# A change to a kernel

A Trainium2 kernel in Tile for eight cores. Each change is traced through the code before it is run; then its result is given, and at the end why.

## The inputs

From the reference program:

~~~python
kernel_name = 'mk_recurrent_d1_jaxref_r8_78caa7'
~~~

The reference program's inputs, by name, type and shape, before any split over the cores:

~~~text
L0_attn_hidden_states: bfloat16 [2, 1024, 512]
L0_attn_in_proj_w: bfloat16 [10304, 512]
L0_attn_conv_weight: bfloat16 [6144, 4]
L0_attn_conv_bias: bfloat16 [6144]
L0_attn_dt_bias: bfloat16 [64]
L0_attn_A_log: bfloat16 [64]
L0_attn_D: bfloat16 [64]
L0_attn_norm_weight: bfloat16 [4096]
L0_attn_out_proj_w: bfloat16 [512, 4096]
L0_ffn_lora_A: bfloat16 [8, 16, 512]
L0_ffn_lora_B: bfloat16 [8, 512, 16]
L0_ffn_W: bfloat16 [512, 512]
L0_ffn_bias: bfloat16 [512]
L0_ffn_lora_weights: bfloat16 [8]
~~~

## The kernel

This version passes the check below.

~~~python
from contextlib import ExitStack
import concourse.bass as bass
from concourse import mybir
from concourse.kernels.custom_comms.mesh import tile_mesh_einops_device
dt = mybir.dt
ALU = mybir.AluOpType
AF = mybir.ActivationFunctionType
BF = dt.bfloat16
F32 = dt.float32
ALL = ("core_a", "core_b", "hbm")
RG = [list(range(8))]
B, L, DM = 2, 1024, 512
NBLK, CPB, Q = 4, 4, 128
LOG_FLOOR = -87.0
NEG = -30000.0
def input_shard_spec():
    return {
        "L0_attn_dt_bias": (ALL,),
        "L0_attn_A_log": (ALL,),
        "L0_attn_D": (ALL,),
        "L0_attn_norm_weight": (ALL,),
        "L0_attn_out_proj_w": (None, ALL),
        "L0_ffn_lora_B": (None, ALL, None),
        "L0_ffn_W": (ALL, None),
        "L0_ffn_bias": (ALL,),
    }
def kernel(tc, ins, outs):
    nc = tc.nc
    V, S, G, T = nc.vector, nc.scalar, nc.gpsimd, nc.tensor
    X = ins["L0_attn_hidden_states"]
    W = ins["L0_attn_in_proj_w"]
    CW, CB_ = ins["L0_attn_conv_weight"], ins["L0_attn_conv_bias"]
    out = outs[0]
    pid = nc.partition_id()
    ET = mybir.EngineType
    with ExitStack() as es:
        cp = es.enter_context(tc.sbuf_pool(name="const", bufs=1))
        wp = es.enter_context(tc.sbuf_pool(name="work", bufs=2))
        kp = es.enter_context(tc.sbuf_pool(name="chunk", bufs=3))
        pmm = es.enter_context(tc.psum_pool(name="pmm", bufs=4))
        psm = es.enter_context(tc.psum_pool(name="psm", bufs=1))
        pa = es.enter_context(tc.psum_pool(name="pa", bufs=2))
        pto = es.enter_context(tc.psum_pool(name="pto", bufs=1))
        xs = [cp.tile([128, CPB, DM], BF, name=f"xs{n}") for n in range(NBLK)]
        xT = [cp.tile([128, CPB * 4, Q], BF, name=f"xT{n}") for n in range(NBLK)]
        wT = {nm: cp.tile([128, 4, r], BF, name=f"wT{nm}") for nm, r in (("c", 128), ("b", 128), ("x", 512), ("z", 512))}
        hb = cp.tile([128, 6, 2, 3 + L], BF, name="hb")
        Gt = cp.tile([128, 16, 128], BF, name="Gt")
        R = cp.tile([128, 8, CPB, 128], BF, name="R")
        ones = cp.tile([128, 128], BF, name="ones")
        mh = cp.tile([128, 4], F32, name="mh")
        eps = cp.tile([128, 1], F32, name="eps")
        sq = cp.tile([128, 512], BF, name="sq")
        w0 = cp.tile([128, 4], F32, name="w0")
        ident = cp.tile([128, 128], BF, name="ident")
        triu = cp.tile([128, 128], BF, name="triu")
        tril = cp.tile([128, 128], BF, name="tril")
        diag = cp.tile([128, 4, 3, 128], BF, name="diag")
        diagBC = cp.tile([128, 2, 4, 128], BF, name="diagBC")
        gm = cp.tile([128, 63], BF, name="gm")
        wdf = cp.tile([128, 4, 72], BF, name="wdf")
        Aneg = cp.tile([128, 8], F32, name="Aneg")
        woT = cp.tile([128, 4, DM], BF, name="woT")
        xcol = cp.tile([128, 16, 64], BF, name="xcol")
        Sst = [cp.tile([128, 512], BF, name=f"Sst{i}") for i in range(2)]
        blk = [dict() for _ in range(NBLK)]
        ck = [dict() for _ in range(16)]
        def load_x(n, c0, c1, eng):
            b, hf = divmod(n, 2)
            eng.dma_start(out=xs[n][:, c0:c1],
                          in_=X[b, hf * 512 + c0 * 128:hf * 512 + c1 * 128, :].rearrange("(c p) d -> p c d", p=128))
        def load_wT(nm, off, rows):
            nc.sync.dma_start_transpose(wT[nm][:], W[bass.ds(pid * rows + off, rows), :])
        def small(name, shape, src, eng):
            t = cp.tile(shape, BF, name=name)
            eng.dma_start(out=t[:], in_=src)
            return t
        bc128 = lambda k, w: ins[k][:].unsqueeze(0).broadcast_to([128, w])
        def pool_diag():
            for bk in range(4):
                G.tensor_tensor(out=diag[:, bk], in0=ident[:].unsqueeze(1).broadcast_to([128, 3, 128]),
                                in1=cwx[:, bk, 1:4].unsqueeze(2).broadcast_to([128, 3, 128]), op=ALU.mult)
            for i, w in enumerate((cwB, cwC)):
                G.tensor_tensor(out=diagBC[:, i], in0=ident[:].unsqueeze(1).broadcast_to([128, 4, 128]),
                                in1=w[:].unsqueeze(2).broadcast_to([128, 4, 128]), op=ALU.mult)
        def pool_mask():
            G.affine_select(out=gm[:], in_=ones[:, 0:63], compare_op=ALU.is_ge, fill=0.0, base=-2,
                            pattern=[[-2, 63]], channel_multiplier=1)
            for cmp, fill, base, pat, cm in (
                    (ALU.is_ge, 0.0, 0, [[0, 8], [1, 128]], -2),
                    (ALU.is_ge, 0.0, 1, [[0, 8], [-1, 128]], 2),
                    (ALU.not_equal, 1.0, -64, [[-1, 8], [0, 128]], 1),
                    (ALU.not_equal, 1.0, -72, [[-1, 8], [0, 128]], 1)):
                G.affine_select(out=R[:, :, 0, :], in_=R[:, :, 0, :], compare_op=cmp, fill=fill, base=base, pattern=pat, channel_multiplier=cm)
        prep = {}
        def prep_small_weights():
            prep["lbT"] = lbT = cp.tile([128, 64], BF, name="lbT")
            pl = psm.tile([128, 512], BF, name="psm")
            T.transpose(pl[:, 0:64], lbs[:].rearrange("o n r -> o (n r)"), ident[0:64, 0:64])
            S.activation(out=lbT[:], in_=pl[:, 0:64], func=AF.Copy, scale=2.0)
        def prep_wdf():
            lbT = prep["lbT"]
            pw = pmm.tile([128, 512], F32, name="pmm")
            pwv = pw[:, 0:288].rearrange("p (k o) -> p k o", k=4)
            for k in range(4):
                ks = slice(k * 128, (k + 1) * 128)
                T.matmul(pwv[:, k, 8:72], lhsT=wf_n[:, ks], rhs=ident[0:64, 0:64], start=True, stop=False)
                T.matmul(pwv[:, k, 8:72], lhsT=la_n[:, ks], rhs=lbT[:], start=False, stop=True)
                T.matmul(pwv[:, k, 0:8], lhsT=wdt_n[:, ks], rhs=ident[0:8, 0:8], start=True, stop=True)
            S.copy(out=wdf[:], in_=pwv)
        def ln_stats(n, cs, mid=None):
            w = len(cs)
            st = wp.tile([128, w, 6], F32, name=f"st{w}")
            mv = wp.tile([128, w, 2], F32, name=f"mv{w}")
            rs = wp.tile([128, w], F32, name=f"rs{w}")
            for i, c in enumerate(cs):
                V.bn_stats(out=st[:, i], in_=xs[n][:, c])
                if mid and i in mid:
                    mid[i]()
            for i, c in enumerate(cs):
                V.bn_aggr(out=mv[:, i], in_=st[:, i])
            if n < 2:
                S.activation(out=rs[:], in_=mv[:, :, 1], func=AF.Ln, bias=eps[:])
                S.activation(out=rs[:], in_=rs[:], func=AF.Exp, scale=-0.5)
            else:
                V.tensor_scalar(out=rs[:], in0=mv[:, :, 1], scalar1=1e-5, scalar2=None, op0=ALU.add)
                G.tensor_tensor(out=rs[:], in0=rs[:], in1=mh[:, 0:w], op=ALU.pow)
            return n, cs, mv, rs
        def ln_norm(n, cs, mv, rs, only):
            for i, c in enumerate(cs):
                if i in only:
                    V.tensor_scalar(out=xs[n][:, c], in0=xs[n][:, c], scalar1=mv[:, i, 0:1], scalar2=rs[:, i:i + 1],
                                    op0=ALU.subtract, op1=ALU.mult)
        def ln_apply(n, cs, mv, rs, split=False):
            if split:
                for h in ((0, 1), (2, 3)):
                    ln_norm(n, cs, mv, rs, h)
                    nc.sync.dma_start_transpose(xT[n][:, h[0] * 4:h[0] * 4 + 8],
                                                xs[n][:, h[0]:h[0] + 2].rearrange("p c d -> p (c d)"))
                return
            ln_norm(n, cs, mv, rs, range(4))
            c0, c1 = cs[0], cs[-1] + 1
            nc.sync.dma_start_transpose(xT[n][:, c0 * 4:c1 * 4], xs[n][:, c0:c1].rearrange("p c d -> p (c d)"))
        def xTk(n, k):
            return xT[n][:].rearrange("p (c k) t -> p c k t", k=4)[:, :, k, :]
        def dtffn(n, later=False):
            d = blk[n]
            if n == 3:
                d["v"] = None
            else:
                d["v"] = cp.tile([128, 8 if n == 2 else CPB, 8], F32, name=f"dtv{n}")
            vt = blk[min(n, 2)]["v"]
            v0 = CPB if n == 3 else 0
            d["fpre"] = cp.tile([128, CPB, 64], F32, name=f"fpre{n}")
            p = psm.tile([128, 512], F32, name="psm")
            pv = p[:, 0:288].rearrange("p (c o) -> p c o", c=CPB)
            for c in range(CPB):
                for k in range(4):
                    T.matmul(pv[:, c, :], lhsT=xT[n][:, c * 4 + k, :], rhs=wdf[:, k, :], start=(k == 0), stop=(k == 3))
            V.tensor_tensor(out=vt[:, v0:v0 + CPB], in0=pv[:, :, 0:8],
                            in1=dtb[:].unsqueeze(1).broadcast_to([128, CPB, 8]), op=ALU.add)
            def fpre():
                V.tensor_tensor(out=d["fpre"][:], in0=pv[:, :, 8:72],
                                in1=fb[:].unsqueeze(1).broadcast_to([128, CPB, 64]), op=ALU.add)
            if later:
                return fpre
            fpre()
        def nle():
            S.preload_act_table_set("natural_log_exp_and_others")
        nch = lambda n: 8 if n == 2 else CPB
        def D_neg(n):
            d = blk[n]
            d["na"] = na = cp.tile([128, nch(n), 8], F32, name=f"dtna{n}")
            V.scalar_tensor_tensor(out=na[:], in0=d["v"][:], scalar=-1.0, in1=d["v"][:], op0=ALU.mult, op1=ALU.min)
        def D_sp(n):
            na = blk[n]["na"]
            S.activation(out=na[:], in_=na[:], func=AF.Exp)
            S.activation(out=na[:], in_=na[:], func=AF.Ln, bias=1.0)
        def D_chain(n, mid=()):
            d = blk[n]
            w = nch(n)
            mk = lambda nm, t=F32: cp.tile([128, w, 8], t, name=f"{nm}{n}")
            v, na = d["v"], d["na"]
            for f in mid:
                f()
            d["dt"] = dtp = mk("dtp")
            V.scalar_tensor_tensor(out=dtp[:], in0=v[:], scalar=0.0, in1=na[:], op0=ALU.max, op1=ALU.add)
            da = mk("da")
            V.scalar_tensor_tensor(out=da[:], in0=dtp[:], scalar=-1.0, in1=Aneg[:].unsqueeze(1).broadcast_to([128, w, 8]),
                                   op0=ALU.mult, op1=ALU.mult)
            V.tensor_scalar(out=da[:], in0=da[:], scalar1=LOG_FLOOR, scalar2=None, op0=ALU.max)
            d["dah"] = dah = cp.tile([128, 2, w, 8], BF, name=f"dah{n}")
            V.tensor_copy(out=dah[:, 0], in_=da[:])
            V.tensor_tensor(out=dah[:, 1], in0=da[:], in1=dah[:, 0], op=ALU.subtract)
            d["ldt"] = ldt = mk("ldt")
            V.tensor_scalar(out=ldt[:], in0=dtp[:], scalar1=1e-18, scalar2=None, op0=ALU.max)
        def D_ldt(n):
            S.activation(out=blk[n]["ldt"][:], in_=blk[n]["ldt"][:], func=AF.Ln)
        def D_cums(n, later=False):
            d = blk[n]
            p = psm.tile([128, 512], F32, name="psm")
            dah = d["dah"]
            w = nch(n)
            W8 = w * 8
            for i, m in enumerate((triu, tril, ones)):
                for j in range(2):
                    T.matmul(p[:, i * W8:(i + 1) * W8], lhsT=m[:], rhs=dah[:, j].rearrange("p c h -> p (c h)"),
                             start=(j == 0), stop=(j == 1))
            cv = p[:, 0:W8].rearrange("p (c h) -> p c h", c=w)
            gs = Gt[:, n * CPB:n * CPB + w]
            q = d["ldt"]
            V.scalar_tensor_tensor(out=q[:], in0=cv, scalar=-1.0, in1=q[:], op0=ALU.mult, op1=ALU.add)
            V.tensor_scalar(out=gs[:, :, 96:104], in0=cv, scalar1=-1.0, scalar2=None, op0=ALU.mult)
            V.scalar_tensor_tensor(out=gs[:, :, 104:112], in0=cv, scalar=-1.0, in1=gs[:, :, 96:104],
                                   op0=ALU.mult, op1=ALU.subtract)
            V.tensor_copy(out=gs[:, :, 64:72], in_=q[:])
            V.tensor_tensor(out=gs[:, :, 72:80], in0=q[:], in1=gs[:, :, 64:72], op=ALU.subtract)
            ewd = cp.tile([128, 3, w, 8], F32, name=f"ewd{n}")
            S.activation(out=ewd[:].rearrange("p a c h -> p (a c h)"), in_=p[:, 0:3 * W8], func=AF.Exp)
            wdt = cp.tile([128, w, 8], BF, name=f"wdt{n}")
            dec = cp.tile([128, w, 8], BF, name=f"dec{n}")
            def post():
                V.tensor_tensor(out=wdt[:], in0=ewd[:, 1], in1=d["dt"][:], op=ALU.mult)
                V.tensor_copy(out=dec[:], in_=ewd[:, 2])
            for m in ((2, 3) if n == 2 else (n,)):
                c0 = (m - n) * CPB
                blk[m]["ewd"] = ewd[:, :, c0:c0 + CPB]
                blk[m]["wdt"] = wdt[:, c0:c0 + CPB]
                blk[m]["dec"] = dec[:, c0:c0 + CPB]
            if later:
                return post
            post()
        def segT(n):
            d = blk[n]
            p = psm.tile([128, CPB, 128], BF, name="psm")
            for c in range(CPB):
                T.transpose(p[:, c, :], Gt[:, n * CPB + c, :], ident[:])
            d["ls"] = ls = wp.tile([128, CPB, 128], BF, name="ls")
            V.tensor_copy(out=ls[:], in_=p[:])
            for i in range(2):
                nc.sync.dma_start(out=R[80 + i:81 + i], in_=ls[96 + 8 * i:104 + 8 * i])
            d["Lm"] = wp.tile([128, CPB, 8, 128], BF, name="Lm")
        def seg(n, q):
            d = blk[n]
            c, i = divmod(q, 2)
            p = pmm.tile([128, 512], F32, name="pmm")
            T.matmul(p[:].rearrange("p (h t) -> p h t", h=4), lhsT=d["ls"][0:82, c, :], rhs=R[0:82, i * 4:(i + 1) * 4, c, :],
                     start=True, stop=True)
            S.activation(out=d["Lm"][:, c, i * 4:(i + 1) * 4, :].rearrange("p h t -> p (h t)"), in_=p[:], func=AF.Exp)
        def inproj(n, i, eng=None):
            b, base = n // 2, (n % 2) * 512
            nm, col = ("x", i) if i < 4 else (("b", 0) if i == 4 else ("c", 0))
            p = pmm.tile([128, 512], F32, name="pmm")
            for k in range(4):
                T.matmul(p[:].rearrange("p (c t) -> p c t", c=CPB), lhsT=wT[nm][:, k, col * 128:(col + 1) * 128],
                         rhs=xTk(n, k), start=(k == 0), stop=(k == 3))
            o = hb[:, i, b, 3 + base:3 + base + 512]
            if eng is V:
                V.tensor_copy(out=o, in_=p[:])
            else:
                S.copy(out=o, in_=p[:])
        def tap0(n, bk):
            b, base = n // 2, (n % 2) * 512
            if "h0" not in blk[n]:
                blk[n]["h0"] = wp.tile([128, 4, 512], BF, name="h0")
            if n == 1 or n and bk < 2:
                S.activation(out=blk[n]["h0"][:, bk], in_=hb[:, bk, b, base:base + 512], func=AF.Identity,
                             scale=w0[:, bk:bk + 1], bias=cbx[:, bk:bk + 1])
            else:
                V.tensor_scalar(out=blk[n]["h0"][:, bk], in0=hb[:, bk, b, base:base + 512], scalar1=cwx[:, bk, 0:1],
                                scalar2=cbx[:, bk:bk + 1], op0=ALU.mult, op1=ALU.add)
        def convbc(n, i, ks=range(4)):
            b, base = n // 2, (n % 2) * 512
            w, bias = (cwB, cbB) if i == 4 else (cwC, cbC)
            if 0 in ks:
                blk[n][f"cv{i}"] = wp.tile([128, 512], F32, name=f"cacc{i}")
            a = blk[n][f"cv{i}"]
            for k in ks:
                src = hb[:, i, b, base + k:base + k + 512]
                if k == 0:
                    V.tensor_scalar(out=a[:], in0=src, scalar1=w[:, 0:1], scalar2=bias[:], op0=ALU.mult, op1=ALU.add)
                else:
                    V.scalar_tensor_tensor(out=a[:], in0=src, scalar=w[:, k:k + 1], in1=a[:], op0=ALU.mult, op1=ALU.add)
        def silubc(n):
            d = blk[n]
            b, base = n // 2, (n % 2) * 512
            for i, nm in ((5, "Cch"), (4, "Bch")):
                d[nm] = t = wp.tile([128, CPB, 128], BF, name=nm)
                tf = t[:].rearrange("p c t -> p (c t)")
                if n < 2:
                    p = pmm.tile([128, 512], F32, name="pmm")
                    for k in range(4):
                        T.matmul(p[:], lhsT=diagBC[:, i - 4, k, :], rhs=hb[:, i, b, base + k:base + k + 512],
                                 start=(k == 0), stop=(k == 3))
                    S.activation(out=tf, in_=p[:], func=AF.Silu, bias=(cbB if i == 4 else cbC)[:])
                else:
                    S.activation(out=tf, in_=d[f"cv{i}"][:], func=AF.Silu)
        def silug(n):
            d = blk[n]
            d["g"] = g = cp.tile([128, CPB, 64], BF, name=f"g{n}")
            S.activation(out=g[:], in_=d["fpre"][:], func=AF.Silu)
        def btok(n):
            d = blk[n]
            p = psm.tile([128, CPB, 128], BF, name="psm")
            for c in range(CPB):
                T.transpose(p[:, c, :], d["Bch"][:, c, :], ident[:])
            d["Btok"] = t = wp.tile([128, CPB, 128], BF, name="Btok")
            V.tensor_copy(out=t[:], in_=p[:])
        ph = lambda ap: ap.rearrange("s (p h) -> s p h", h=8)
        bc = lambda ap: ap.unsqueeze(1).broadcast_to([128, 64, 8])
        def convx(i):
            n, c = divmod(i, CPB)
            b, base = n // 2, (n % 2) * 512
            p = pmm.tile([128, 512], F32, name="pmm")
            pv = p[:].rearrange("s (b q) -> s b q", b=4)
            o = base + c * 128
            for bk in range(4):
                for k in range(4):
                    lt = blk[n]["h0"][:, bk, c * 128:(c + 1) * 128] if k == 0 else hb[:, bk, b, o + k:o + k + 128]
                    T.matmul(pv[:, bk, :], lhsT=lt, rhs=ident[:] if k == 0 else diag[:, bk, k - 1, :],
                             start=(k == 0), stop=(k == 3))
            ck[i]["x"] = x = kp.tile([128, 512], BF, name="xc")
            S.activation(out=x[:].rearrange("s (p h) -> s h p", h=8), in_=p[:].rearrange("s (h p) -> s h p", h=8), func=AF.Silu)
        def zproj(i):
            n, c = divmod(i, CPB)
            p = pmm.tile([128, 512], F32, name="pmm")
            for k in range(4):
                T.matmul(p[:], lhsT=xT[n][:, c * 4 + k, :], rhs=wT["z"][:, k, :], start=(k == 0), stop=(k == 3))
            ck[i]["sz"] = sz = kp.tile([128, 512], BF, name="sz")
            S.activation(out=sz[:], in_=p[:], func=AF.Silu)
        def xD(i):
            e = ck[i]
            e["xD"] = y = kp.tile([128, 512], BF, name="xD")
            G.tensor_tensor(out=ph(y[:]), in0=ph(e["x"][:]), in1=bc(Db[:]), op=ALU.mult)
        def xw(i):
            n, c = divmod(i, CPB)
            if n % 2 == 1 and c == CPB - 1:
                return
            e = ck[i]
            e["xw"] = y = kp.tile([128, 512], BF, name="xw")
            (V if c == 0 and n else G).tensor_tensor(out=ph(y[:]), in0=ph(e["x"][:]), in1=bc(blk[n]["wdt"][:, c, :]), op=ALU.mult)
        def cb(i):
            n, c = divmod(i, CPB)
            d, e = blk[n], ck[i]
            p = psm.tile([128, 512], F32, name="psm")
            T.matmul(p[:, 0:128], lhsT=d["Bch"][:, c, :], rhs=d["Cch"][:, c, :], start=True, stop=True)
            cbm = kp.tile([128, 128], BF, name="cbm")
            V.tensor_tensor(out=cbm[:], in0=p[:, 0:128], in1=triu[:], op=ALU.mult)
            M = d["Lm"][:, c]
            V.tensor_tensor(out=M, in0=M, in1=cbm[:].unsqueeze(1).broadcast_to([128, 8, 128]), op=ALU.mult)
        def yoff(i):
            n, c = divmod(i, CPB)
            e = ck[i]
            if n % 2 == 0 and c == 0:
                e["t2"] = e["xD"]
                return
            p = pa.tile([128, 512], F32, name="pa")
            T.matmul(p[:], lhsT=blk[n]["Cch"][:, c, :], rhs=Sst[n // 2][:], start=True, stop=True)
            t1 = kp.tile([128, 512], BF, name="t1")
            V.tensor_tensor(out=ph(t1[:]), in0=ph(p[:]), in1=bc(blk[n]["ewd"][:, 0, c, :]), op=ALU.mult)
            if not (n % 2 == 1 and c == CPB - 1):
                e["sd"] = sd = kp.tile([128, 512], BF, name="sd")
            e["t2"] = t = kp.tile([128, 512], BF, name="t2")
            (V if i == 15 else G).tensor_tensor(out=t[:], in0=t1[:], in1=e["xD"][:], op=ALU.add)
        def sdec(i):
            n, c = divmod(i, CPB)
            if "sd" in ck[i]:
                V.tensor_tensor(out=ph(ck[i]["sd"][:]), in0=ph(Sst[n // 2][:]), in1=bc(blk[n]["dec"][:, c, :]), op=ALU.mult)
        def state(i):
            n, c = divmod(i, CPB)
            e = ck[i]
            St = Sst[n // 2]
            if n % 2 == 1 and c == CPB - 1:
                return
            p = pa.tile([128, 512], F32, name="pa")
            T.matmul(p[:], lhsT=blk[n]["Btok"][:, c, :], rhs=e["xw"][:], start=True, stop=True)
            if n % 2 == 0 and c == 0:
                V.tensor_copy(out=St[:], in_=p[:])
            else:
                V.tensor_tensor(out=St[:], in0=p[:], in1=e["sd"][:], op=ALU.add)
        def ydiag(i):
            n, c = divmod(i, CPB)
            e = ck[i]
            p = pa.tile([128, 512], F32, name="pa")
            pv = ph(p[:])
            xv = ph(e["x"][:])
            for h in range(8):
                T.matmul(pv[:, :, h], lhsT=blk[n]["Lm"][:, c, h, :], rhs=xv[:, :, h], start=True, stop=True)
            e["p"] = pv
        def ysum(i):
            e = ck[i]
            pv = e["p"]
            e["y"] = y = kp.tile([128, 512], BF, name="y")
            V.tensor_tensor(out=y[:].rearrange("s (h p) -> s p h", h=8), in0=pv, in1=ph(e["t2"][:]), op=ALU.add)
            e["yz"] = yz = kp.tile([128, 512], BF, name="yz")
            V.tensor_tensor(out=yz[:], in0=y[:], in1=e["sz"][:], op=ALU.mult)
        def ynormA(i):
            e = ck[i]
            e["ss"] = ss = kp.tile([128, 1], F32, name="ss")
            S.activation(out=sq[:], in_=e["y"][:], func=AF.Square, accum_out=ss[:])
        def ynormB(i):
            e = ck[i]
            ss = e["ss"]
            V.tensor_scalar(out=ss[:], in0=ss[:], scalar1=1.0 / 512, scalar2=1e-5, op0=ALU.mult, op1=ALU.add)
            e["rr"] = rr = kp.tile([128, 1], F32, name="rr")
            G.tensor_tensor(out=rr[:], in0=ss[:], in1=mh[:, 0:1], op=ALU.pow)
        def yT(i, act):
            e = ck[i]
            p = pto.tile([128, 4, 128], BF, name="pto")
            for k in range(4):
                T.transpose(p[:, k, :], e["yz"][:, k * 128:(k + 1) * 128], ident[:])
            e["yT"] = t = kp.tile([128, 4, 128], BF, name="yT")
            if act:
                S.copy(out=t[:], in_=p[:])
            else:
                V.tensor_copy(out=t[:], in_=p[:])
        def outp(i):
            e = ck[i]
            p = (pto if i < 14 else pmm).tile([128, 512], F32, name="pto" if i < 14 else "pmm")
            for k in range(4):
                T.matmul(p[:], lhsT=e["yT"][:, k, :], rhs=woT[:, k, :], start=(k == 0), stop=(k == 3))
            j, o = piece_of[i]
            if o == 0:
                po_t[j] = wp.tile([128, len(pieces[j]), DM], BF, name="po")
            S.activation(out=po_t[j][:, o, :], in_=p[:], func=AF.Copy, scale=e["rr"][:])
        pieces = [range(0, 4), range(4, 8), range(8, 12), range(12, 14), range(14, 16)]
        piece_of = {}
        for j, r in enumerate(pieces):
            for i in r:
                piece_of[i] = (j, i - r[0])
        po_t = {}
        xch = {}
        def rscat(j, stream=None):
            r = pieces[j]
            xch[j] = s = cp.tile([128, len(r), 64], BF, name=f"rsout{j}")
            tile_mesh_einops_device(tc, s[:], po_t[j][:], reduce="R p c (S f) -> S p c f", op=ALU.add, sizes={"S": 8},
                                    replica_groups=RG, stream=stream)
        def gate(j):
            r = pieces[j]
            w = len(r)
            n, c0 = divmod(r[0], CPB)
            xch[j, "o"] = o = cp.tile([128, w, 64], BF, name=f"o{j}")
            V.tensor_tensor(out=o[:], in0=xch[j][:], in1=blk[n]["g"][:, c0:c0 + w], op=ALU.mult)
            V.tensor_tensor(out=o[:], in0=o[:], in1=xcol[:, r[0]:r[0] + w, :], op=ALU.add)
        def gather(j, stream=None):
            r = pieces[j]
            w = len(r)
            n, c0 = divmod(r[0], CPB)
            f = wp.tile([128, w, 8, 64], BF, name="f")
            tile_mesh_einops_device(tc, f[:], xch[j, "o"][:], repeat="R p c f -> S p c R f", replica_groups=RG, stream=stream)
            b, t0 = n // 2, (n % 2) * 512 + c0 * 128
            nc.sync.dma_start(out=out[b, t0:t0 + w * 128, :].rearrange("(c p) d -> p c d", p=128),
                              in_=f[:].rearrange("p c r f -> p c (r f)"))
        es.enter_context(tc.manual_schedule(engines={ET.PE, ET.Activation, ET.Pool, ET.SP, ET.DVE}))
        load_x(0, 0, 2, nc.sync)
        load_x(0, 2, 4, nc.sync)
        load_wT("c", 9216, 128)
        load_wT("b", 8192, 128)
        load_x(1, 0, 4, nc.sync)
        dtb = small("dtb", [128, 8], bc128("L0_attn_dt_bias", 8), nc.sync)
        alog = small("alog", [128, 8], bc128("L0_attn_A_log", 8), nc.sync)
        fb = small("fb", [128, 64], bc128("L0_ffn_bias", 64), nc.sync)
        load_wT("x", 4096, 512)
        lb_n = small("lb_n", [64, 8, 16], ins["L0_ffn_lora_B"][:, :, :].rearrange("n o r -> o n r"), S)
        lw_b = small("lw_b", [64, 8], ins["L0_ffn_lora_weights"][:].unsqueeze(0).broadcast_to([64, 8]), S)
        wf_n = small("wf_n", [64, DM], ins["L0_ffn_W"][:, :], S)
        nle()
        la_n = small("la_n", [128, DM], ins["L0_ffn_lora_A"][:, :, :].rearrange("n r d -> (n r) d"), S)
        wdt_n = small("wdt_n", [8, DM], W[bass.ds(pid * 8 + 10240, 8), :], S)
        cwC = small("cwC", [128, 4], CW[bass.ds(pid * 128 + 5120, 128), :], G)
        cbC = small("cbC", [128, 1], CB_[bass.ds(pid * 128 + 5120, 128)].unsqueeze(1), G)
        cwB = small("cwB", [128, 4], CW[bass.ds(pid * 128 + 4096, 128), :], G)
        V.memset(ones[:], 1.0)
        V.memset(sq[:], 0.0)
        V.memset(mh[:], -0.5)
        V.memset(eps[:], 1e-5)
        V.memset(hb[:, :, :, 0:3], 0.0)
        V.memset(R[:, :, 0, :], NEG)
        V.memset(Gt[:].rearrange("p c k -> p (c k)").bitcast(dt.uint32), 0)
        V.memset(Gt[:, :, 80:82], -1.0)
        G.affine_select(out=ident[:], in_=ones[:], compare_op=ALU.is_equal, fill=0.0, base=0,
                        pattern=[[-1, 128]], channel_multiplier=1)
        cbB = small("cbB", [128, 1], CB_[bass.ds(pid * 128 + 4096, 128)].unsqueeze(1), G)
        cwx = small("cwx", [128, 4, 4], CW[bass.ds(pid * 512, 512), :].rearrange("(b p) k -> p b k", p=128), G)
        G.affine_select(out=triu[:], in_=ones[:], compare_op=ALU.is_ge, fill=0.0, base=0,
                        pattern=[[1, 128]], channel_multiplier=-1)
        G.affine_select(out=tril[:], in_=ones[:], compare_op=ALU.is_gt, fill=0.0, base=0,
                        pattern=[[-1, 128]], channel_multiplier=1)
        lbs = cp.tile([64, 8, 16], BF, name="lbs")
        G.tensor_tensor(out=lbs[:], in0=lb_n[:], in1=lw_b[:].unsqueeze(2).broadcast_to([64, 8, 16]), op=ALU.mult)
        pool_mask()
        cbx = small("cbx", [128, 4], CB_[bass.ds(pid * 512, 512)].rearrange("(b p) -> p b", p=128), G)
        pool_diag()
        pwarm = pto.tile([128, 512], F32, name="pto")
        def warm(m):
            for q in range(m):
                T.matmul(pwarm[:], lhsT=ones[:], rhs=sq[:], start=True, stop=True)
        def xT_pe(n, c, eng):
            p = pmm.tile([128, 4, 128], BF, name="pmm")
            for k in range(4):
                T.transpose(p[:, k, :], xs[n][:, c, k * 128:(k + 1) * 128], ident[:])
            if eng is S:
                S.copy(out=xT[n][:, c * 4:c * 4 + 4, :], in_=p[:])
            else:
                V.tensor_copy(out=xT[n][:, c * 4:c * 4 + 4, :], in_=p[:])
        warm(13)
        a = ln_stats(0, (0, 1))
        prep_small_weights()
        warm(3)
        b_ = ln_stats(0, (2, 3))
        prep_wdf()
        ln_norm(*a, (0, 1))
        ln_norm(*b_, (0, 1))
        xT_pe(0, 0, S)
        xT_pe(0, 1, S)
        xT_pe(0, 2, S)
        xT_pe(0, 3, V)
        V.tensor_copy(out=Gt[:, :, 0:63], in_=gm[:].unsqueeze(1).broadcast_to([128, 16, 63]))
        fp = []
        def mid0():
            fp.append(dtffn(0, later=True))
            D_neg(0)
            D_sp(0)
            inproj(0, 5)
        def mid1():
            D_chain(0)
            D_ldt(0)
            fp[0]()
            inproj(0, 4)
        V.tensor_scalar(out=Aneg[:], in0=alog[:], scalar1=80.0, scalar2=None, op0=ALU.min)
        S.activation(out=Aneg[:], in_=Aneg[:], func=AF.Exp)
        l1 = ln_stats(1, (0, 1, 2, 3), {0: mid0, 1: mid1})
        inproj(0, 0)
        post0 = D_cums(0, later=True)
        inproj(0, 1)
        _, _, mv1, rs1 = l1
        nb1 = cp.tile([128, 2], F32, name="nb1")
        V.scalar_tensor_tensor(out=nb1[:], in0=mv1[:, 2:4, 0], scalar=-1.0, in1=rs1[:, 2:4], op0=ALU.mult, op1=ALU.mult)
        for c in (2, 3):
            S.activation(out=xs[1][:, c], in_=xs[1][:, c], func=AF.Identity, scale=rs1[:, c:c + 1], bias=nb1[:, c - 2:c - 1])
        ln_norm(*l1, (0,))
        segT(0)
        ln_norm(*l1, (1,))
        xT_pe(1, 0, V)
        xT_pe(1, 1, V)
        xT_pe(1, 2, S)
        xT_pe(1, 3, S)
        post0()
        for c in range(1, CPB):
            V.tensor_copy(out=R[0:80, :, c, :], in_=R[0:80, :, 0, :])
        load_wT("z", 0, 512)
        load_x(2, 0, 4, nc.sync)
        load_x(3, 0, 4, nc.sync)
        nc.sync.dma_start_transpose(woT[:], ins["L0_attn_out_proj_w"][:, :])
        nw = small("nw", [128, 4], ins["L0_attn_norm_weight"][:].rearrange("(b p) -> p b", p=128), nc.sync)
        Db = small("Db", [128, 8], bc128("L0_attn_D", 8), nc.sync)
        inproj(0, 2)
        dtffn(1)
        D_neg(1)
        D_sp(1)
        D_chain(1)
        inproj(0, 3)
        D_ldt(1)
        seg(0, 0)
        seg(0, 1)
        D_cums(1)
        for q in range(2, 6):
            seg(0, q)
        for bk in range(4):
            tap0(0, bk)
        inproj(1, 5, eng=V)
        seg(0, 6)
        seg(0, 7)
        inproj(1, 4, eng=V)
        l2 = ln_stats(2, (0, 1, 2, 3))
        for b in range(2):
            nc.sync.dma_start(out=xcol[:, b * 8:(b + 1) * 8, :],
                              in_=X[b, :, bass.ds(pid * 64, 64)].rearrange("(c p) o -> p c o", p=128))
        V.tensor_copy(out=w0[:], in_=cwx[:, :, 0])
        fill = {0: [(1, 1), (1, 2)], 1: [(1, 3), (2, 5)], 2: [(2, 4)], 3: [(2, 0), (2, 1)], 4: [(2, 2)], 5: [(2, 3)],
                7: [(3, 5), (3, 4)], 8: [(3, 0), (3, 1)], 9: [(3, 2)], 10: [(3, 3)]}
        bcw = ([(5, (0, 1, 2))], [(5, (3,)), (4, (0, 1))], [(4, (2, 3))], [])
        sg = []
        for s in range(16):
            n, c = divmod(s, CPB)
            i, j, k = s, s - 1, s - 2
            A = i < 16
            Bc = 0 <= j < 16
            Cc = 0 <= k < 16
            nx = n + 1 if A and n + 1 < NBLK else None
            nd = n + 2 if A and n + 2 < NBLK else None
            fl = fill.get(s, [])
            ex = nx is not None and c == 3
            pop = lambda m: [sg.pop(0)() for _ in range(min(m, len(sg)))]
            late = c == 0 and A and n
            if Bc:
                yoff(j)
            pop(1)
            if ex:
                convx(i)
                zproj(i)
                nle()
                if s == 3:
                    D_sp(2)
                sg = [(lambda q=q, nx=nx: seg(nx, q)) for q in range(8)]
            if Cc:
                yT(k, act=not ex and not late)
                ynormB(k)
            wait_x = c == 1 and n
            if Bc and not wait_x:
                sdec(j)
                state(j)
            pop(1)
            if s == 0:
                silubc(0)
                convx(0)
                zproj(0)
                xw(0)
                xD(0)
                G.tensor_tensor(out=woT[:], in0=woT[:], in1=nw[:].unsqueeze(2).broadcast_to([128, 4, 512]), op=ALU.mult)
                silug(0)
                inproj(1, 0)
            if A:
                cb(i)
                if s == 0:
                    btok(0)
                    ln_apply(*l2)
            if s == 15:
                gate(2)
                gather(2)
            if late or s == 15:
                ydiag(j)
                ysum(j)
            if late and nx:
                for q in bcw[c]:
                    convbc(nx, *q)
            pop(1)
            if late:
                outp(k)
                pop(8)
                for q in fl:
                    inproj(*q)
            if s == 15:
                zproj(i)
            if A and s and not ex:
                convx(i)
            if A and s:
                xw(i)
                xD(i)
            for jj, r in enumerate(pieces):
                if k == r[-1] + 1:
                    rscat(jj)
                if jj < 2 and k == r[-1] + 4:
                    gather(jj)
            if Bc and wait_x:
                sdec(j)
                state(j)
            if Bc and not late and s != 15:
                ydiag(j)
                ysum(j)
            if s == 3:
                D_chain(2)
            pop(1)
            if Cc and not late:
                outp(k)
            if nx and nx > 1 and c == 1:
                segT(nx)
            if nx and nx > 1 and not late:
                for q in bcw[c]:
                    convbc(nx, *q)
            pop(1)
            if A and not ex and 0 < s < 15:
                zproj(i)
            if Bc:
                ynormA(j)
            for jj, r in enumerate(pieces):
                if jj < 2 and k == r[-1] + 3:
                    gate(jj)
            if s == 2:
                dtffn(2)
            if ex:
                btok(nx)
            if s == 3:
                D_ldt(2)
            if not late:
                for q in fl[:1]:
                    inproj(*q, eng=V if ex else None)
            if ex:
                pop(2)
            if not late:
                for q in fl[1:]:
                    inproj(*q, eng=V if ex else None)
            if s == 3:
                D_cums(2)
            if ex:
                pop(1)
            if s == 1:
                segT(nx)
            if s == 2:
                dtffn(3)
                D_neg(2)
            if nx and c:
                for q in ((), (0, 1), (2, 3), ())[c]:
                    tap0(nx, q)
            if nx and c == 2:
                silubc(nx)
                silug(nx)
            if s == 0:
                l3 = ln_stats(3, (0, 1, 2, 3))
            if s == 1:
                ln_apply(*l3)
        yoff(15)
        ydiag(15)
        yT(14, act=True)
        rscat(3)
        ynormB(14)
        ysum(15)
        ynormA(15)
        outp(14)
        ynormB(15)
        yT(15, act=False)
        outp(15)
        gate(3)
        gather(3, stream=1)
        rscat(4)
        gate(4)
        gather(4, stream=1)
~~~

## The check

Each version is built for the chip and then run in the instruction-level simulator with its race detector on. The run must end, and the outputs must be finite and agree with the reference within bounds. A version can fail by a data race, a semaphore race, a deadlock, NaN or inf, wrong values, a read of memory that it has not written, or a refusal by the build. The simulator fills memory that was never written with NaN and refuses most reads of bytes that still belong to an earlier tile. Tile gives a tile its slot at its first write; tiles of one tag take their slots in the order in which the code first writes them, while other ready work may be reordered; a deadlock over slots is found when the kernel is built. The race detector takes semaphore waits and drains, with what follows from them, as order. Queue order serves between TensorE's matmuls and transposes, except in the row-tile case below; on another engine it does not order a compute instruction's write after an earlier compute instruction's read, whatever the distance. It also counts as data races, when nothing orders them, two engines on one PSUM bank and 32-partition quadrant, reads included; two matmuls from different row tiles of one tiling mode into one bank and quadrant; and two Pool instructions in which different Q7 cores both read or both write the same 16 partitions, the cores being counted from each operand's start partition. A wait on an engine's compute instruction covers its earlier compute instructions. Most reads of SBUF or PSUM bytes last written under another tensor's name are refused, padding included.

## Change 1, to the kernel above

~~~diff
--- before.py
+++ after.py
@@ -455,8 +455,8 @@
         load_x(0, 0, 2, nc.sync)
         load_x(0, 2, 4, nc.sync)
         load_wT("c", 9216, 128)
+        load_x(1, 0, 4, nc.sync)
         load_wT("b", 8192, 128)
-        load_x(1, 0, 4, nc.sync)
         dtb = small("dtb", [128, 8], bc128("L0_attn_dt_bias", 8), nc.sync)
         alog = small("alog", [128, 8], bc128("L0_attn_A_log", 8), nc.sync)
         fb = small("fb", [128, 64], bc128("L0_ffn_bias", 64), nc.sync)
@@ -514,38 +514,37 @@
         xT_pe(0, 0, S)
         xT_pe(0, 1, S)
         xT_pe(0, 2, S)
-        xT_pe(0, 3, V)
-        V.tensor_copy(out=Gt[:, :, 0:63], in_=gm[:].unsqueeze(1).broadcast_to([128, 16, 63]))
-        fp = []
-        def mid0():
-            fp.append(dtffn(0, later=True))
-            D_neg(0)
-            D_sp(0)
-            inproj(0, 5)
-        def mid1():
-            D_chain(0)
-            D_ldt(0)
-            fp[0]()
-            inproj(0, 4)
+        l1 = ln_stats(1, (0, 1, 2, 3), {2: lambda: xT_pe(0, 3, V)})
         V.tensor_scalar(out=Aneg[:], in0=alog[:], scalar1=80.0, scalar2=None, op0=ALU.min)
+        fp0 = dtffn(0, later=True)
+        D_neg(0)
+        D_sp(0)
         S.activation(out=Aneg[:], in_=Aneg[:], func=AF.Exp)
-        l1 = ln_stats(1, (0, 1, 2, 3), {0: mid0, 1: mid1})
-        inproj(0, 0)
-        post0 = D_cums(0, later=True)
-        inproj(0, 1)
+        inproj(0, 5)
         _, _, mv1, rs1 = l1
         nb1 = cp.tile([128, 2], F32, name="nb1")
         V.scalar_tensor_tensor(out=nb1[:], in0=mv1[:, 2:4, 0], scalar=-1.0, in1=rs1[:, 2:4], op0=ALU.mult, op1=ALU.mult)
+        ln_norm(*l1, (0,))
+        D_chain(0)
+        D_ldt(0)
+        ln_norm(*l1, (1,))
         for c in (2, 3):
             S.activation(out=xs[1][:, c], in_=xs[1][:, c], func=AF.Identity, scale=rs1[:, c:c + 1], bias=nb1[:, c - 2:c - 1])
-        ln_norm(*l1, (0,))
-        segT(0)
-        ln_norm(*l1, (1,))
+        inproj(0, 4)
+        post0 = D_cums(0, later=True)
         xT_pe(1, 0, V)
         xT_pe(1, 1, V)
+        V.tensor_copy(out=Gt[:, :, 0:63], in_=gm[:].unsqueeze(1).broadcast_to([128, 16, 63]))
+        inproj(0, 0)
+        segT(0)
         xT_pe(1, 2, S)
         xT_pe(1, 3, S)
+        inproj(0, 1)
+        fp0()
         post0()
+        dtffn(1)
+        D_neg(1)
+        D_sp(1)
         for c in range(1, CPB):
             V.tensor_copy(out=R[0:80, :, c, :], in_=R[0:80, :, 0, :])
         load_wT("z", 0, 512)
@@ -555,20 +554,18 @@
         nw = small("nw", [128, 4], ins["L0_attn_norm_weight"][:].rearrange("(b p) -> p b", p=128), nc.sync)
         Db = small("Db", [128, 8], bc128("L0_attn_D", 8), nc.sync)
         inproj(0, 2)
-        dtffn(1)
-        D_neg(1)
-        D_sp(1)
         D_chain(1)
-        inproj(0, 3)
         D_ldt(1)
         seg(0, 0)
         seg(0, 1)
         D_cums(1)
-        for q in range(2, 6):
+        inproj(0, 3)
+        for q in range(2, 5):
             seg(0, q)
+        inproj(1, 5, eng=V)
+        seg(0, 5)
         for bk in range(4):
             tap0(0, bk)
-        inproj(1, 5, eng=V)
         seg(0, 6)
         seg(0, 7)
         inproj(1, 4, eng=V)
~~~

### Trace

1. The diff, hunk by hunk.
 - Hunk 1: `load_x(1, 0, 4, nc.sync)` moves ahead of `load_wT("b", 8192, 128)`. It touches `xs[1]`, `wTb` and the SP queue.
 - Hunk 2a: `mid0` and `mid1` vanish. `ln_stats(1, ...)` moves up and carries `xT_pe(0, 3, V)` as a hook at index 2. It touches `xs[1]`, tags `st4`/`mv4`/`rs4`, one `pmm` tile and `xT[0]`.
 - Hunk 2b: `fp0 = dtffn(0, later=True)`, `D_neg(0)`, `D_sp(0)`, the Aneg Exp and `inproj(0, 5)` follow. These touch tag `psm`, `dtv0`, `dtna0`, `Aneg` and `hb`.
 - Hunk 2c: `ln_norm` on `xs[1]` is interleaved with `D_chain(0)` and `D_ldt(0)`; then `inproj(0, 4)`, `D_cums(0, later=True)` (tag `psm`), and the `Gt[:, :, 0:63]` copy after `xT_pe(1, 1, V)`.
 - Hunk 2d: `segT(0)` (tag `psm`), `inproj(0, 1)`, then `fp0()`, `post0()`, and `dtffn(1)`, `D_neg(1)`, `D_sp(1)` before the R copies.
 - Hunk 3: `inproj(0, 3)` and `inproj(1, 5, eng=V)` shift among the `seg` calls.

2. Hunk 1. Does anything read `xs[1]` or `wTb` earlier than its load? First reader of `xs[1]` is `V.bn_stats(out=st[:, i], in_=xs[n][:, c])`, traced far later; `wTb` is first read in `inproj(0, 4)`. Both transposes stay on SP, a single stream, so the corruption that the Trainium skill's DMA page describes for two transposing streams is not introduced. Closed.

3. `ln_stats` with the hook. At `i == 2` the hook transposes `xs[0][:, 3]`. Normalised data there comes from `ln_norm(*b_, (0, 1))`, whose `cs` is (2, 3), traced before. The PSUM tile of the hook is one of four `pmm` slots and is evacuated at once by `V.tensor_copy`. The hook needs no result of `ln_stats(1)`. Closed.

4. `Aneg`. `V.tensor_scalar(out=Aneg[:], in0=alog[:], ...)` and the Exp both precede `D_chain(0)`, where `in1=Aneg[:]` is read. `D_neg(0)` reads `dtv0`, written inside `dtffn(0)`. `D_sp(0)` follows `D_neg(0)`. Closed.

5. `xs[1]` normalisation. Chunk 0 by `ln_norm(*l1, (0,))`, chunk 1 by `(1,)`, chunks 2 and 3 by the ScalarE Identity with `nb1`. All four precede `xT_pe(1, 0..3)`. `nb1` is written before the loop. `dtffn(1)` now comes after all four `xT_pe(1, ...)`, so `xT[1]` is complete. Closed.

6. The deferred read of `psm`. The pool is `psm = es.enter_context(tc.psum_pool(name="psm", bufs=1))`. `pmm` 4, `psm` 1, `pa` 2 and `pto` 1 make 8 banks, the whole PSUM per partition, so `psm` has one slot, in one bank.
 Every tile in it is named `psm` and so shares that slot. Tiles by first write near the change:
 - P1: `prep_small_weights`, read at once by the ScalarE Copy.
 - P2: `dtffn(0)`, `p = psm.tile([128, 512], F32, name="psm")`, written by 16 matmuls (4 chunks by 4 k).
 - P3: `D_cums(0)`, written by 6 matmuls (3 masks by 2 halves).
 - P4: `segT(0)`, four transposes.
 - P5: `dtffn(1)`.
 P2 has two readers: the add into `vt`, which is immediate, and the closure `V.tensor_tensor(out=d["fpre"][:], in0=pv[:, :, 8:72], ...)`, which runs only when `fp0()` is called.

7. Where the closure sits. Question: is the last access of P2 before the first write of P3?
 In the earlier code `mid1` calls `fp[0]()`, and `D_cums(0, later=True)` comes after `ln_stats` has returned: P2 is finished before P3 starts.
 In the changed code the order is `fp0 = dtffn(0, later=True)`, ..., `post0 = D_cums(0, later=True)`, ..., `segT(0)`, ..., `inproj(0, 1)`, `fp0()`. The read of P2 is traced after P3 and P4 have both been requested from the one slot.

8. What waits on what. The slot of P2 is released after all its accessors, the closure's read included.
 - PE: first matmul of P3 waits for the release of P2.
 - DVE: `V.scalar_tensor_tensor(out=q[:], in0=cv, ...)` in `D_cums(0)` waits for the P3 matmuls.
 - DVE: the `fpre` add stands later in the DVE stream than that `q` instruction, and later than segT's `V.tensor_copy(out=ls[:], in_=p[:])`.
 So the P2 release needs the `fpre` add, which needs DVE to get past the `q` instruction, which needs P3's matmuls, which need the P2 release. A cycle.

9. Can the scheduler break it by hoisting the `fpre` add? Its operands are ready: P2 is written, and `fb` is loaded early. Free reordering of DVE would allow it.
 But `es.enter_context(tc.manual_schedule(engines={ET.PE, ET.Activation, ET.Pool, ET.SP, ET.DVE}))` precedes all these instructions and names both PE and DVE, so both are taken to keep the written order. The internals of that call are not printed; the name, and the hand-interleaved order of the whole body, support this reading. The cycle stands.

10. Could P3 instead overwrite P2 and leave the add to read wrong data? No: Tile withholds the slot until P2's release, so neither a race nor wrong values is the first outcome. `post0` is not the same hazard: it reads `ewd` and `d["dt"]`, SBUF tiles of the `const` pool, not PSUM.

11. The remaining moves. The `Gt[:, :, 0:63]` copy still precedes `segT(0)`, which transposes `Gt[:, n * CPB + c, :]`; columns 64 to 111 come from `D_cums(0)` before it. Columns 63 and 112 to 127 keep the memset zero.
 The R copies write partitions 0 to 79; segT's DMAs write 80 and 81. The first `seg(0, 0)` comes after both. Closed.
 P5 in `dtffn(1)` is evacuated at once, before `D_cums(1)`.

12. Hunk 3. `tap0(0, bk)` reads `hb[:, bk, 0, 0:512]`, written by `inproj(0, 0..3)`, all earlier; `inproj(0, 3)` now precedes `seg(0, 2)`. `inproj(1, 5, eng=V)` needs `xT[1]` and `wTc`, both ready. Each `pmm` tile is evacuated inside its own call, so four slots suffice. `h0` keeps its allocation point inside `tap0`. No new operand breaks an engine rule: no Pool instruction gains a PSUM operand. Closed.

13. Weighing. Only one fault appears: `fp0()` holds the sole `psm` slot across `D_cums(0)` and `segT(0)`. It is met under the written order on every run, and at build time, where slot deadlocks are found. The one route to a pass would be DVE leaving written order, which the manual schedule argues against. The forecast is a deadlock.

Verdict before the run: it deadlocks (chance of passing: 4 in 100).

### Result

The version deadlocked.

~~~text
concourse.bass_interp.DeadlockException: Deadlock detected!
Tile psm_368 (needed by I-369, InstMatmult from kernel.py::207) is waiting for a slot of tag 'psm' (without tag= or offset=, a tile's tag is its name) of pool 'psm' (bufs=1); all of that tag's slots are held by psm_316.
If the tiles on a line above must be live at the same time, raise bufs= for their tag or give some of them another tag.
Core 0, ins I-370, InstMatmult from kernel.py::207 deadlocked waiting for instruction I-369, InstMatmult from kernel.py::207 to start in instruction I-370
Core 0, ins I-371, InstMatmult from kernel.py::207 deadlocked waiting for instruction I-370, InstMatmult from kernel.py::207 to start in instruction I-371
Core 0, ins I-375, InstTensorScalarPtr from kernel.py::212 deadlocked waiting for instruction I-370, InstMatmult from kernels/ti
~~~

## Trying a fix

Steps 7 and 8 found this fault. `psm_368`, first written by I-369 at line 207, is the tile of `D_cums(0)`; the holder `psm_316` is that of `dtffn(0)`, kept by the late `fp0()`. The I-375 line is cut.

~~~diff
--- before.py
+++ after.py
@@ -532,4 +532,5 @@
             S.activation(out=xs[1][:, c], in_=xs[1][:, c], func=AF.Identity, scale=rs1[:, c:c + 1], bias=nb1[:, c - 2:c - 1])
         inproj(0, 4)
+        fp0()
         post0 = D_cums(0, later=True)
         xT_pe(1, 0, V)
@@ -541,5 +542,4 @@
         xT_pe(1, 3, S)
         inproj(0, 1)
-        fp0()
         post0()
         dtffn(1)
~~~

The deferred `fpre` add now precedes the first write of `D_cums(0)`, so the single `psm` slot is free again. Its inputs, `fb` and the finished matmuls of `dtffn(0)`, need nothing later. No tile, bank or byte is added. Every later `psm` tile is evacuated before the next one, and each `pmm` tile inside its own call. The remaining risk is a second fault in the reordered prologue that the deadlock hid; none was found. Chance of passing: 94 in 100.

The patched version passed the check.

The run confirms that reading `psm_316` before `D_cums(0)` starts is enough for the check; the patched version was not run on a chip. The patch cures the fault by moving one call. It gives up only the change's late place for the `fpre` add, while `post0()` stays late. Directly after `D_ldt(0)` the code offers another place. The two hunks passed together, and neither was tested alone.

## Why change 1 failed

What decides the case is the tag's single slot, which the pool's `bufs=1` and the message both state. A tile keeps its slot until its last access, and a read deferred in a closure counts. Here that read stood on DVE behind the `q` instruction of `D_cums(0)`, which needs the matmuls that wait for the slot. In the original kernel `mid1` called `fp[0]()` inside `ln_stats(1, ...)`, ahead of `D_cums(0, later=True)`, which kept the tiles apart.

On a chip. The build stops while the instructions are being ordered, so no program exists and nothing reaches a chip.

The trace in hindsight. Two details are false, and neither bears on the forecast. Step 11 says that columns 64 to 111 of `Gt` come from `D_cums(0)`, but it writes only 64 to 79 and 96 to 111; columns 80 and 81 come from `V.memset(Gt[:, :, 80:82], -1.0)`, and 82 to 95 keep the memset zero. Step 12 says that `hb[:, bk, 0, 0:512]` is written by `inproj(0, 0..3)`, but columns 0 to 2 come from `V.memset(hb[:, :, :, 0:3], 0.0)`. Steps 6 to 8 decided it, and their counts hold.

Step 9 rested on a reading of `manual_schedule`, whose body is not printed; the result fits that reading, since the add was not hoisted. Step 10's claim that the slot is withheld rather than overwritten is settled by the message. The patched version keeps the other moves of the change, so the doubts that steps 2 to 5, 11 and 12 closed raised no fault in the check.

To carry over. When calls are reordered, look for a read of a tile, in a closure or not, that is now traced after the first write of the later tile that needs its slot. This holds in any SBUF or PSUM pool and for any number of slots. Such a read deadlocks if an instruction that must run before it, by data or by its engine's kept order, needs the later tile; placing the read before that first write avoids this cycle.
